# Filler transposes on the tensor engine during the start-up phase, written to a scratch part of a PSUM bank

A Trainium2 kernel in raw Bass, reviewed for correctness before it was run.

## The reference

~~~python
import numpy as np
import jax
import jax.numpy as jnp
def _softmax(x, axis=-1):
    return jax.nn.softmax(x, axis=axis)
def _gelu(x):
    return jax.nn.gelu(x, approximate=True)
def _silu(x):
    return jax.nn.silu(x)
def _sigmoid(x):
    return jax.nn.sigmoid(x)
def _layernorm(x, axis=-1, eps=1e-05):
    m = jnp.mean(x, axis=axis, keepdims=True)
    v = jnp.var(x, axis=axis, keepdims=True)
    return (x - m) / jnp.sqrt(v + eps)
def _scatter_add(tgt, idx, src, axis=0):
    return tgt.at[idx].add(src)
def _segment_sum(src, seg, n):
    return jax.ops.segment_sum(src, seg, n)
kernel_name = 'mk_recurrent_d1_jaxref_r8_319757'
def setup_inputs(seed: int=0):
    np.random.seed(seed)
    _w = jnp.asarray
    def _L0_attn_setup():
        import jax, jax.numpy as jnp
        import numpy as np
        D_MODEL = 128
        N_SCALES = 2
        R_MIN, R_MAX = (0.9, 0.999)
        TH_MIN, TH_MAX = (0.01, 1.0)
        B, S, D_IN = (4, 512, 128)
        D_PER = D_MODEL // N_SCALES
        def _scan_op(q_i, q_j):
            a_i, b_i = q_i
            a_j, b_j = q_j
            return (a_i * a_j, a_j * b_i + b_j)
        key = jax.random.key(seed)
        ks = jax.random.split(key, 16)
        scale = 1.0 / np.sqrt(D_IN)
        inp = {'x': jax.random.normal(ks[0], (B, S, D_IN), jnp.float32)}
        k = 1
        for i in range(N_SCALES):
            inp[f'W_re{i}'] = jax.random.normal(ks[k], (D_IN, D_PER), jnp.float32) * scale
            k += 1
            inp[f'b_re{i}'] = jnp.zeros((D_PER,), jnp.float32)
            inp[f'W_im{i}'] = jax.random.normal(ks[k], (D_IN, D_PER), jnp.float32) * scale
            k += 1
            inp[f'b_im{i}'] = jnp.zeros((D_PER,), jnp.float32)
        inp['W_gate'] = jax.random.normal(ks[k], (D_MODEL, D_MODEL), jnp.float32) * (1.0 / np.sqrt(D_MODEL))
        inp['b_gate'] = jnp.zeros((D_MODEL,), jnp.float32)
        return inp
    _L0_attn_in = _L0_attn_setup()
    def _L0_ffn_setup():
        import jax, jax.numpy as jnp
        import numpy as np
        B, T, D = (1, 128, 128)
        E, S, H = (8, 2, 512)
        key = jax.random.key(seed)
        kx, kg, k1, k2, k3 = jax.random.split(key, 5)
        X = jax.random.normal(kx, (B, T, D), jnp.float32)
        Wg = jax.random.normal(kg, (D, E), jnp.float32) * 0.02
        bg = jnp.zeros((E,), jnp.float32)
        W1 = jax.random.normal(k1, (E, D, H), jnp.float32) * 0.02
        W3 = jax.random.normal(k3, (E, D, H), jnp.float32) * 0.02
        W2 = jax.random.normal(k2, (E, H, D), jnp.float32) * 0.02
        return {'X': X, 'Wg': Wg, 'bg': bg, 'W1': W1, 'W2': W2, 'W3': W3}
    _L0_ffn_in = _L0_ffn_setup()
    _d = {'L0_attn_x': _L0_attn_in['x'], 'L0_attn_W_re0': _L0_attn_in['W_re0'], 'L0_attn_b_re0': _L0_attn_in['b_re0'], 'L0_attn_W_im0': _L0_attn_in['W_im0'], 'L0_attn_b_im0': _L0_attn_in['b_im0'], 'L0_attn_W_re1': _L0_attn_in['W_re1'], 'L0_attn_b_re1': _L0_attn_in['b_re1'], 'L0_attn_W_im1': _L0_attn_in['W_im1'], 'L0_attn_b_im1': _L0_attn_in['b_im1'], 'L0_attn_W_gate': _L0_attn_in['W_gate'], 'L0_attn_b_gate': _L0_attn_in['b_gate'], 'L0_ffn_Wg': _L0_ffn_in['Wg'], 'L0_ffn_bg': _L0_ffn_in['bg'], 'L0_ffn_W1': _L0_ffn_in['W1'], 'L0_ffn_W2': _L0_ffn_in['W2'], 'L0_ffn_W3': _L0_ffn_in['W3']}
    _x0 = _d['L0_attn_x']
    _d['L0_attn_x'] = jax.random.normal(jax.random.fold_in(jax.random.key(seed), 1), (16, 256, 128), dtype=_x0.dtype)
    del _x0
    return _d
def reference(L0_attn_x, L0_attn_W_re0, L0_attn_b_re0, L0_attn_W_im0, L0_attn_b_im0, L0_attn_W_re1, L0_attn_b_re1, L0_attn_W_im1, L0_attn_b_im1, L0_attn_W_gate, L0_attn_b_gate, L0_ffn_Wg, L0_ffn_bg, L0_ffn_W1, L0_ffn_W2, L0_ffn_W3):
    def _L0_attn_ref(x, W_re0, b_re0, W_im0, b_im0, W_re1, b_re1, W_im1, b_im1, W_gate, b_gate):
        import jax, jax.numpy as jnp
        import numpy as np
        D_MODEL = 128
        N_SCALES = 2
        R_MIN, R_MAX = (0.9, 0.999)
        TH_MIN, TH_MAX = (0.01, 1.0)
        B, S, D_IN = (4, 512, 128)
        D_PER = D_MODEL // N_SCALES
        def _scan_op(q_i, q_j):
            a_i, b_i = q_i
            a_j, b_j = q_j
            return (a_i * a_j, a_j * b_i + b_j)
        r_vals = np.linspace(R_MAX, R_MIN, N_SCALES)
        th_vals = np.linspace(TH_MIN, TH_MAX, N_SCALES)
        Ws = [(W_re0, b_re0, W_im0, b_im0), (W_re1, b_re1, W_im1, b_im1)]
        h_scales = []
        for i in range(N_SCALES):
            r = float(r_vals[i])
            theta = float(th_vals[i])
            a_c = np.complex64(r * np.exp(1j * theta))
            W_re, b_re, W_im, b_im = Ws[i]
            b = (x @ W_re + b_re + 1j * (x @ W_im + b_im)).astype(jnp.complex64) * (1.0 - r)
            a = jnp.full(b.shape, a_c, dtype=jnp.complex64)
            _, h = jax.lax.associative_scan(_scan_op, (a, b), axis=1)
            h_scales.append(h.real)
        h = jnp.concatenate(h_scales, axis=-1)
        gate = jax.nn.sigmoid(h @ W_gate + b_gate)
        return gate * h
    def _L0_ffn_ref(X, Wg, bg, W1, W2, W3):
        import jax, jax.numpy as jnp
        import numpy as np
        B, T, D = (1, 128, 128)
        E, S, H = (8, 2, 512)
        logits = jnp.einsum('btd,de->bte', X, Wg) + bg
        topv, topi = jax.lax.top_k(logits, S)
        w = jax.nn.softmax(topv, axis=-1)
        xs = X[:, :, None, :] * w[..., None]
        out = X
        for e in range(E):
            h = jax.nn.silu(jnp.einsum('btsd,dh->btsh', xs, W1[e])) * jnp.einsum('btsd,dh->btsh', xs, W3[e])
            y = jnp.einsum('btsh,hd->btsd', h, W2[e])
            mask = (topi == e)[..., None]
            out = out + jnp.where(mask, y, 0.0).sum(axis=2)
        return out
    x = L0_attn_x
    xn = _layernorm(x, axis=-1)
    s = _L0_attn_ref(xn, L0_attn_W_re0, L0_attn_b_re0, L0_attn_W_im0, L0_attn_b_im0, L0_attn_W_re1, L0_attn_b_re1, L0_attn_W_im1, L0_attn_b_im1, L0_attn_W_gate, L0_attn_b_gate)
    g = _silu(_L0_ffn_ref(xn, L0_ffn_Wg, L0_ffn_bg, L0_ffn_W1, L0_ffn_W2, L0_ffn_W3))
    x = x + s * g
    return x
_drawn_inputs = setup_inputs
def setup_inputs(seed=0):
    import zlib
    import numpy as np
    out = dict(_drawn_inputs(seed))
    spreads = {'L0_attn_b_re0': (0.0, 0.8),
     'L0_attn_b_im0': (0.0, 0.8),
     'L0_attn_b_re1': (0.0, 0.8),
     'L0_attn_b_im1': (0.0, 0.8),
     'L0_attn_b_gate': (0.0, 0.8),
     'L0_ffn_bg': (0.0, 0.8)}
    factors = {'L0_attn_W_re0': 8.0,
     'L0_attn_W_im0': 8.0,
     'L0_attn_W_gate': 8.0,
     'L0_ffn_Wg': 8.0,
     'L0_ffn_W1': 8.0,
     'L0_ffn_W2': 8.0,
     'L0_ffn_W3': 8.0}
    for name, (base, spread) in spreads.items():
        noise = np.random.default_rng([zlib.crc32(name.encode()), seed]).standard_normal(out[name].shape)
        drawn = base * np.exp(spread * noise) if base else spread * noise
        out[name] = jnp.asarray(drawn.astype(out[name].dtype))
    for name, factor in factors.items():
        out[name] = (out[name] * factor).astype(out[name].dtype)
    return out
~~~

## The kernel before

This version passed the check below.

Parts that the change does not touch are left out, as marked.

~~~python
from contextlib import ExitStack
import numpy as np
import concourse.bass as bass
import concourse.mybir as mybir
F32 = mybir.dt.float32
F32R = mybir.dt.float32r
BF16 = mybir.dt.bfloat16
I32 = mybir.dt.int32
U32 = mybir.dt.uint32
ALU = mybir.AluOpType
ACT = mybir.ActivationFunctionType
X = mybir.AxisListType.X
P = 128
B, S, D = 16, 256, 128
TOK = B * S
NT = TOK // P
E, K, HID = 8, 2, 512
NC = HID // P
SC = 2
DP = D // SC
UW = 2 * SC * DP
GT = 8
NG = NT // GT
GB = GT // 2
HT4 = GT // 2
ROWS = K * GT
ROW = D + 1
REG = TOK + 2 * P
IDLE = E * REG
CT = 4
CHUNKS = NT // CT
EC = 3 * NC
EW = EC * P
DUMP = K * TOK
EPS = 1e-5
LOWEST = -3.0e38
R_VALS = np.linspace(0.999, 0.9, SC)
TH_VALS = np.linspace(0.01, 1.0, SC)
MOST = K * TOK // P + E - 1
SURE = [-(-(K * GT * P * (g + 1) - E * (P - 1)) // P) for g in range(NG - 1)]
FULL = [min(n, 34) for n in SURE]
PAIRS, REST = (MOST - FULL[-1] - (E - 1)) // 2, E
PHASE = [b - a for a, b in zip([0] + FULL, FULL)] + [PAIRS, REST]
WIDTH = [1] * (NG - 1) + [2, 1]
OPENS = [sum(PHASE[:g]) for g in range(NG + 1)]
UNITS = [w for n, w in zip(PHASE, WIDTH) for _ in range(n)]
J = len(UNITS)
TILE = [sum(UNITS[:j]) for j in range(J)]
TILES = sum(UNITS)
TURN, YB = 12, 8
FIRST_PAIR, WEIGHTS = OPENS[NG - 1], 3
def phase_of(j):
    return max(g for g in range(NG + 1) if OPENS[g] <= j)
def mixing_tables():
    blocks = np.zeros((P, SC, 2, 2, P), np.float64)
    sums = np.zeros((2, SC, S), np.float64)
    lag = np.arange(P)[None, :] - np.arange(P)[:, None]
    for i in range(SC):
        a = complex(np.complex64(float(R_VALS[i]) * np.exp(1j * float(TH_VALS[i]))))
        powers = float(np.float32(1.0 - float(R_VALS[i]))) * np.exp(np.log(a) * np.arange(S))
        for part, f in enumerate((powers.real, -powers.imag)):
            blocks[:, i, part, 0] = np.where(lag >= 0, f[np.maximum(lag, 0)], 0.0)
            blocks[:, i, part, 1] = f[lag + P]
            sums[part, i] = np.cumsum(f)
    return blocks.reshape(P, -1).astype(np.float32), sums.reshape(2, -1).astype(np.float32)
STEPS = {
    0: (("turn", 0),), 1: (("gate", 0),), 2: (("back", 0),), 3: (("project", 1, 0),), 4: (("project", 1, 2),),
    5: (("tokens", 2, 0),), 6: (("mix", 1, 0), ("tokens", 2, 1)), 7: (("logits", 2), ("mix", 1, 1)),
    9: (("turn", 1),), 10: (("places", 2), ("gate", 1)), 11: (("back", 1),), 12: (("count", 2),),
    13: (("project", 2, 0),), 14: (("project", 2, 2),), 15: (("mix", 2, 0),), 16: (("tokens", 3, 0),),
    17: (("mix", 2, 1), ("tokens", 3, 1)), 18: (("logits", 3),), 20: (("turn", 2),), 21: (("places", 3), ("gate", 2)),
    22: (("back", 2),), 23: (("count", 3),), 24: (("project", 3, 0),), 25: (("project", 3, 2),),
    27: (("mix", 3, 0),), 28: (("mix", 3, 1),), 30: (("turn", 3),), 31: (("gate", 3),), 32: (("back", 3),),
}
STATS_AT = {2: 0, 3: 10}
NORM_AT = {2: 4, 3: 14}
ROUTE_AT = {2: 8, 3: 19}
ROWS_AT = {2: 11, 3: 22}
SCATTER_AT = {2: 12, 3: 23}
PLAN_AT = {1: 3, 2: 14, 3: 25, 4: 31}
REST_AT = {0: 0, 1: 7, 2: 18, 3: 29}
ROWS_EACH, SCATTER_EACH, EACH = 2, 2, 2
HALF = ROWS // 2
ROUTE_STEPS, PLAN_STEPS, REST_STEPS = 20, 16, 6
CHOSEN, PAUSE = 17, 14
Y_EARLY = 3
WARM = 52
SPLIT, LAID = (0, 1, 2, 4, 3, 6), (5, 7)
PLACE = (0, 1, 2, 3, 0, 1, 2, 0)
X_LOAD_AT, XN_STORE_AT = {3: 8}, {2: 8, 3: 18}
TAIL_AT = {52: 0, 53: 1, 54: 2, 55: 3}
def steps_after(t):
    return STEPS.get(t, ())
def sent_down(j):
    if UNITS[j] == 1:
        return [j - 1] if j and UNITS[j - 1] == 2 else [j - 2] if j > 1 and UNITS[j - 2] == 1 else []
    return [j - 2, j - 1] if UNITS[j - 1] == 1 else [j - 1]
def build(nc, x, w_re0, b_re0, w_im0, b_im0, w_re1, b_re1, w_im1, b_im1, w_gate, b_gate,
          w_g, b_g, w1, w2, w3, mix, mix_sums, out):
    rows_dram = nc.dram_tensor("rows_dram", (IDLE + 2 * P, ROW), F32).ap()
    y_dram = nc.dram_tensor("y_dram", (K * TOK, D), F32).ap()
    xn_dram = nc.dram_tensor("xn_dram", (TOK, D), F32).ap()
    x_tiles = x.rearrange("b (h p) d -> p (b h) d", p=P)
    out_tiles = out.rearrange("b (h p) d -> p (b h) d", p=P)
    xn_tiles = xn_dram.rearrange("(p n) d -> p n d", p=P)
    y_tiles = y_dram.rearrange("(s p n) d -> p s n d", p=P, s=K)
    w_proj, b_proj = (w_re0, w_im0, w_re1, w_im1), (b_re0, b_im0, b_re1, b_im1)
    ctx = ExitStack()
    with ctx:
        def sb(name, shape, dt):
            return ctx.enter_context(nc.sbuf_tensor(name, shape, dt))
        def sem(name):
            return ctx.enter_context(nc.semaphore(name))
        ew = sb("ew", [P, E * EC, 2, P], F32R)
        pair = ew[:].rearrange("p c s d -> p (c s d)")[:, 0:K * NT * D].bitcast(F32).rearrange(
            "p (s n d) -> p s n d", s=K, d=D)
        stage = sb("stage", [P, 2 * EW], F32)
        silu = stage[:, 0:2 * HID].rearrange("p (k w) -> p k w", k=2)
        hid = stage[:, 2 * HID:4 * HID].rearrange("p (k w) -> p k w", k=2)
        y = stage[:, 4 * HID:6 * HID].rearrange("p (k d) -> p k d", d=D)
        pair_sum = stage[:, 0:4 * HID].rearrange("p (k w) -> p k w", w=HID)
        silu2 = stage[:, 4 * HID:6 * HID].rearrange("p (k w) -> p k w", w=HID)
        WB = 4
        gated = sb("gated", [P, NT, D], F32)
        early = sb("early", [P, NT, D], F32)
        x_in_sb, h, x_all = early[:, 2 * GT:3 * GT], early[:, 3 * GT:4 * GT], early[:]
        xn = [early[:, GT * k:GT * (k + 1)] for k in range(2)]
        x_of = [x_in_sb, xn[1], x_in_sb, x_in_sb]
        u = sb("u", [P, 2, GT, UW], F32R)
        u_hi, u_lo = u[:, 0], u[:, 1]
        ht_hi, ht_lo = (u[:, s, 0:HT4].rearrange("p (h i) d -> p h (i d)", h=2) for s in range(2))
        xn_all = u[:].rearrange("p s i d -> p (s i d)").bitcast(F32).rearrange("p (n d) -> p n d", d=D)
        tanh_t = gated[:].rearrange("p (n i) d -> p n (i d)", i=HT4)
        ident = sb("ident", [P, P], F32)
        minus_r = sb("minus_r", [P, P], F32R)
        ones_bf = sb("ones_bf", [P, P], BF16)
        before = sb("before", [P, P], BF16)
        first_key = sb("first_key", [P, E], F32)
        region = sb("region", [P, E], F32)
        keep_sum = sb("keep_sum", [P, E, GT + 1], F32)
        half_power = sb("half_power", [P, GT], F32)
        pad_row = sb("pad_row", [P, ROW], F32)
        PW = UW + E
        proj_hi, proj_lo = sb("proj_hi", [P, UW], F32R), sb("proj_lo", [P, UW], F32R)
        route_hi_lo = sb("route_hi_lo", [P, 2 * E], F32R)
        gate_hi, gate_lo = sb("gate_hi", [P, D], F32R), sb("gate_lo", [P, D], F32R)
        gbias, g_bias = sb("gbias", [P, 1], F32), sb("g_bias", [P, E], F32)
        mix_hi_lo = sb("mix", [P, 2, SC * 4 * P], F32R)
        mix_hi, mix_lo = mix_hi_lo[:, 0], mix_hi_lo[:, 1]
        h_bias = sb("h_bias", [P, 2, D], F32)
        tables = gated[:].rearrange("p i d -> p (i d)")
        ew_raw = [stage[:, 0:EW], stage[:, EW:2 * EW], tables[:, NT * D - EW:],
                  early[:, 2 * GT:4 * GT].rearrange("p i d -> p (i d)")[:, 0:EW]]
        ones, tables = tables[:, 0:P], tables[:, P:]
        mix_raw, tables = tables[:, 0:SC * 4 * P], tables[:, SC * 4 * P:]
        proj_raw, tables = tables[:, 0:PW], tables[:, PW:]
        gate_raw, tables = tables[:, 0:D], tables[:, D:]
        sums, tables = tables[0:2, 0:SC * S], tables[:, SC * S:]
        pbias, gbias_raw = tables[0:2, 0:D], tables[:, D:D + 1]
        stats = sb("stats", [P, GT, 6], F32)
        moments = sb("moments", [P, 2, GT, 2], F32)
        var_eps, rstd, nmr = (sb(n, [P, GT], F32) for n in ("var_eps", "rstd", "nmr"))
        xt_hi_lo = sb("xt", [P, 2, 2, HT4 * P], F32R)
        xt_hi, xt_lo = xt_hi_lo[:, 0], xt_hi_lo[:, 1]
        rows = sb("rows", [P, ROWS, ROW], F32)
        NW = 2 * NC * 2 * P
        standing = [u[:, s].rearrange("p i d -> p (i d)") for s in range(2)] + [
            mix_hi_lo[:].rearrange("p s d -> p (s d)")]
        slot_row = sb("slot_row", [P, 2, ROWS], U32)
        logits, logits2 = sb("logits", [P, GT, E], F32), sb("logits2", [P, GT, E], F32)
        key = sb("key", [P, 2, GT, E], F32)
        chosen = sb("chosen", [P, K, GT, E], F32)
        best, best_key = sb("best", [P, K, GT], F32), sb("best_key", [P, K, GT], F32)
        gap, turn_w = sb("gap", [P, GT], F32), sb("turn_w", [P, GT], F32)
        weight = sb("weight", [P, K, GT], F32)
        mask, prefix = sb("mask", [P, E, GT + 1], BF16), sb("prefix", [P, E, GT + 1], BF16)
        position = sb("position", [P, E, GT], F32)
        picked = sb("picked", [P, K, GT, E], F32)
        NMAX = max(PHASE)
        plan = sb("plan", [1, 2 * J + E], I32)
        steps = sb("steps", [1, NMAX], F32)
        count, avail, tile_end, jump, used, taken, hop = (
            sb(n, [1, E], F32) for n in ("count", "avail", "tile_end", "jump", "used", "taken", "hop"))
        base = sb("base", [1, 1], F32)
        padded, tiles_i, left_i, units_i = (sb(n, [1, E], I32) for n in ("padded", "tiles_i", "left_i", "units_i"))
        passed = sb("passed", [1, NMAX, E], F32)
        plan_f, plan_g = sb("plan_f", [1, 2, NMAX], F32), sb("plan_g", [1, NMAX], F32)
        row = sb("row", [P, TURN, ROW], F32)
        rt_hi, rt_lo = sb("row_t_hi", [P, 2 * P], F32R), sb("row_t_lo", [P, 2 * P], F32R)
        hid_t = sb("hid_t", [P, 4, HID], F32R)
        hid_t_lo = xt_hi_lo[:].rearrange("p s h d -> p (s h) d")
        banks = [ctx.enter_context(nc.psum_tensor(f"bank{i}", [P, 512], F32)) for i in range(8)]
        y_bank, rt_bank = banks[3], banks[4][:, 0:2 * P]
        xt_bank = [(banks[6], banks[0]), (banks[6], banks[7]), (banks[7], banks[7]), (banks[7], banks[7])]
        route_bank = [banks[4]] + [banks[7]] * (NG - 1)
        logits_at = [b[:, 0:2 * GT * E] for b in route_bank]
        pos_at = [b[:, 2 * GT * E:3 * GT * E] for b in route_bank]
        count_at = [b[:, 3 * GT * E:3 * GT * E + E] for b in route_bank]
        h_bank = ht_bank = gate_bank = banks[5:7]
        u_bank = [banks[0:4]] + [(banks[5], banks[6], banks[5], banks[6])] * (NG - 1)
        PAIRS = (2, 3, 0, 1)
        consts_in, proj_in, mix_in = sem("consts_in"), sem("proj_in"), sem("mix_in")
        filled, made = sem("filled"), sem("made")
        split_hi, split_lo = sem("split_hi"), sem("split_lo")
        mix_hi_done, mix_lo_done = sem("mix_hi_done"), sem("mix_lo_done")
        hb_ready, hb_done = sem("hb_ready"), sem("hb_done")
        x_first, x_in = sem("x_first"), [sem(f"x_in{k}") for k in range(2)]
        w_in = [sem(f"w_in{k}") for k in range(WB)]
        w_hi_done, w_lo_done = sem("w_hi_done"), sem("w_lo_done")
        w_hi_laid, lay_ready, w_laid = sem("w_hi_laid"), sem("lay_ready"), sem("w_laid")
        xn_out = [sem(f"xn_out{k}") for k in range(2)]
        stats_done, moments_done, var_done = sem("stats_done"), sem("moments_done"), sem("var_done")
        rstd_done, nmr_done = sem("rstd_done"), sem("nmr_done")
        xn_done = [sem(f"xn_done{k}") for k in range(2)]
        xt_ready, xt_hi_done, xt_lo_done = sem("xt_ready"), sem("xt_hi_done"), sem("xt_lo_done")
        logits_ready, route = sem("logits_ready"), sem("route")
        gap_done, turn_w_done, weight_done = sem("gap_done"), sem("turn_w_done"), sem("weight_done")
        prefix_done, pos_ready, idx_done = sem("prefix_done"), sem("pos_ready"), sem("idx_done")
# ... lines 219 to 239 left out
        N_CONSTS = 8
        PARTS = len(TAIL_AT)
        PART = NT // PARTS
# ... lines 243 to 246 left out
        def turning(j):
            n = UNITS[:j].count(2) % 2
            return banks[2 * n], banks[2 - 2 * n]
        def bank_of(j, half):
            return turning(j)[0] if half else banks[1]
        def hidden(j, half):
            t = TILE[j] + half
# ... lines 254 to 374 left out
        def _(pool):
            pool.memset(ones, 1.0).then_inc(filled, 1)
            pool.memset(half_power[:], -0.5).then_inc(filled, 1)
            pool.wait_ge(filled, 2)
            pool.affine_select(out=ident[:], in_=ones, compare_op=ALU.is_equal, fill=0.0, base=0,
                               pattern=[[-1, P]], channel_multiplier=1).then_inc(made, 1)
            def inverse_deviation(q):
# ... lines 382 to 458 left out
        def _(act):
# ... lines 460 to 471 left out
            def weights_laid(e):
                for m in range(3):
                    act.wait_ge(lay_ready, 3 * LAID.index(e) + m + 1)
                    at = e * EC + m * NC
                    act.activation(ew[:, at:at + NC, 1], banks[m][:].rearrange("p (c d) -> p c d", c=NC),
                                   ACT.Copy).then_inc(w_laid, 1)
            def normed(q, half):
# ... lines 479 to 517 left out
            def other_tables_hi():
                act.wait_ge(consts_in, 16 * N_CONSTS)
                act.activation(gate_hi[:], gate_raw, ACT.Copy).then_inc(split_hi, 1)
                act.wait_ge(made, 1)
                act.activation(minus_r[:], ident[:], ACT.Copy, scale=-1.0).then_inc(split_hi, 1)
                act.wait_ge(mix_in, 16)
                act.activation(mix_hi, mix_raw, ACT.Copy).then_inc(mix_hi_done, 1)
# ... lines 525 to 618 left out
            for c in range(CHUNKS):
                act.wait_ge(sum_ready, c + 1)
                if c >= 2:
                    act.wait_ge(prod_done, c - 1)
                act.activation(silu2[:, c % 2], banks[c][:], ACT.Silu).then_inc(silu2_done, 1)
        @block.vector
        def _(dve):
# ... lines 626 to 937 left out
            for j in range(J):
# ... lines 939 to 941 left out
                spread(t)
                if UNITS[j] == 2:
                    multiplied(t, bank_of(j, 0), bank_of(j, 0)[:])
                    small_step(t, 0)
                    if alone:
                        hidden_lo(j - 1)
                    small_step(t, 1)
                    for step in steps_after(t):
                        after_step(*step)
                    small_step(t, 2)
                    small_step(t, 3)
                    spread(t + 1)
                    multiplied(t + 1, bank_of(j, 1), bank_of(j, 1)[:])
                    small_step(t + 1, 0)
                    row_lo(j + 1)
                    small_step(t + 1, 1)
                    if alone:
                        results(j - 2)
                    hidden_lo(j)
                else:
                    multiplied(t, banks[1], hid[:, t % 2])
                    small_step(t, 0)
                    if j + 1 < J:
                        row_lo(j + 1)
                    small_step(t, 1)
                    if alone:
                        hidden_lo(j - 1)
                t += UNITS[j] - 1
                small_step(t, 2)
                for d in sent_down(j)[alone and UNITS[j] == 2:]:
                    results(d)
                small_step(t, 3)
            hidden_lo(J - 1)
            results(J - 2)
            results(J - 1)
            def pair_added(c):
                dve.wait_ge(pair_in[c], 16)
                dve.tensor_tensor(pair_sum[:, c // 2], chunk_of(pair[:, 0], c), chunk_of(pair[:, 1], c), ALU.add
                                  ).then_inc(pair_sum_done, 1)
            dve.wait_ge(tail_in, 32 * PARTS)
            for c in range(CHUNKS):
                if c % 2 == 0:
                    pair_added(c + 1)
                dve.wait_ge(silu2_done, c + 1)
                dve.scalar_tensor_tensor(out=chunk_of(gated, c), in0=silu2[:, c % 2], scalar=0.5,
                                         in1=chunk_of(gated, c), op0=ALU.mult, op1=ALU.mult).then_inc(prod_done, 1)
                dve.wait_ge(prod_done, c + 1)
                dve.tensor_tensor(chunk_of(gated, c), chunk_of(gated, c), chunk_of(x_all, c), ALU.add
                                  ).then_inc(res_done, 1)
        @block.tensor
        def _(pe):
            def product(to, lhs, rhs, first=True, last=True):
                (a_hi, a_lo), (b_hi, b_lo) = lhs, rhs
                pe.matmul(to, a_hi, b_hi, start=first, stop=False, skip_group_check=True)
                pe.matmul(to, a_hi, b_lo, start=False, stop=False, skip_group_check=True)
                return pe.matmul(to, a_lo, b_hi, start=False, stop=last, skip_group_check=True)
            def tokens_t(q, half):
                pe.wait_ge(xn_done[half], HT4 * (q + 1))
                if q:
                    pe.wait_ge(xt_lo_done, 2 * q + (half if q > 1 else 0))
                if q > 1:
                    pe.wait_ge(idx_done, q)
                    pe.wait_ge(count_seen, q)
                for i in range(HT4):
                    t = pe.transpose(xt_bank[q][half][:, i * P:(i + 1) * P], xn[q % 2][:, half * HT4 + i], ident[:])
                t.then_inc(xt_ready, 1)
            def group_logits(q):
                if q == 0:
                    pe.wait_ge(split_lo, 1)
                pe.wait_ge(xt_lo_done, 2 * q + 2)
                for i in range(GT):
                    half, at = i // HT4, (i % HT4) * P
                    to = logits_at[q][:, 2 * i * E:2 * (i + 1) * E]
                    pe.matmul(to, xt_hi[:, half, at:at + P], route_hi_lo[:], start=True, stop=False,
                              skip_group_check=True)
                    mm = pe.matmul(to[:, 0:E], xt_lo[:, half, at:at + P], route_hi_lo[:, 0:E], start=False,
                                   stop=True, skip_group_check=True)
                mm.then_inc(logits_ready, 1)
            def places(q):
                pe.wait_ge(prefix_done, q + 1)
                to = pos_at[q].rearrange("p (e i) -> p e i", e=E)
                pe.matmul(to, before[:], mask[:, :, 1:GT + 1], start=True, stop=False, skip_group_check=True)
                pe.matmul(to, ones_bf[:], prefix[:, :, 0:GT], start=False, stop=True, skip_group_check=True
                          ).then_inc(pos_ready, 1)
            def count_rows(q):
                pe.wait_ge(carry_done, q + 1)
                pe.matmul(count_at[q], ones_bf[:], mask[:, :, 0], start=True, stop=True, skip_group_check=True
                          ).then_inc(count_ready, 1)
            def projection(q, first):
                if q == 0:
                    pe.wait_ge(split_lo, 2)
                for n in range(first, first + 2):
                    p = PAIRS[n]
                    if q and n < 2:
                        pe.wait_ge(gated_done, 2 * (q - 1) + n + 1)
                    elif q:
                        pe.wait_ge(u_lo_done, NC * q + n - 1)
                    for i in (2 * p, 2 * p + 1):
                        half, at = i // HT4, (i % HT4) * P
                        mm = product(u_bank[q][n][:, (i % 2) * UW:(i % 2 + 1) * UW],
                                     (xt_hi[:, half, at:at + P], xt_lo[:, half, at:at + P]),
                                     (proj_hi[:], proj_lo[:]))
                    mm.then_inc(u_ready, 1)
            def bias_of_h():
                pe.wait_ge(consts_in, 16 * N_CONSTS)
                for tb in range(2):
                    for i in range(SC):
                        mm = pe.matmul(h_bank[0][:, tb * D + i * DP:tb * D + (i + 1) * DP],
                                       sums[:, i * S + tb * P:i * S + (tb + 1) * P],
                                       pbias[:, i * DP:(i + 1) * DP], start=True, stop=True)
                mm.then_inc(hb_ready, 1)
            def mixing(q, tb):
                if q == 0 and tb == 0:
                    pe.wait_ge(mix_lo_done, 1)
                    pe.wait_ge(hb_done, 1)
                if q == 0 and tb == 1:
                    pe.wait_ge(xt_lo_done, 4)
                pe.wait_ge(u_lo_done, (q + 1) * NC)
                halves = [(0, 1), (1, 0)] if tb else [(0, 0)]
                for i in range(SC):
                    to = h_bank[tb][:].rearrange("p (b s c) -> p b s c", b=GB, s=SC)[:, :, i]
                    terms = [(src, blk, part) for src, blk in halves for part in range(2)]
                    for n, (src, blk, part) in enumerate(terms):
                        at = ((i * 2 + part) * 2 + blk) * P
                        col = (i * 2 + part) * DP
                        v = [t.rearrange("p (b t) c -> p t b c", t=2)[:, src, :, col:col + DP]
                             for t in (u_hi, u_lo)]
                        mm = product(to, (mix_hi[:, at:at + P], mix_lo[:, at:at + P]), v,
                                     n == 0, n == len(terms) - 1)
                mm.then_inc(h_ready, 1)
            def h_t(q):
                pe.wait_ge(h_done, q * 2 + 2)
                for half in range(2):
                    for i in range(HT4):
                        t = pe.transpose(ht_bank[half][:, i * P:(i + 1) * P], h[:, half * HT4 + i], ident[:])
                    t.then_inc(ht_ready, 1)
            def gate(q):
                if q == 0:
                    pe.wait_ge(split_lo, 4)
                for half in range(2):
                    pe.wait_ge(ht_lo_done, q * 2 + half + 1)
                    product(gate_bank[half][:], (gate_hi[:], gate_lo[:]), (ht_hi[:, half], ht_lo[:, half])
                            ).then_inc(gate_ready, 1)
            def tanh_back(q):
                for half in range(2):
                    pe.wait_ge(tanh_done, q * 2 + half + 1)
                    for i in range(HT4):
                        t = pe.transpose(gate_bank[half][:, i * P:(i + 1) * P],
                                         tanh_t[:, 2 * q + half, i * P:(i + 1) * P], ident[:])
                    t.then_inc(tanh_ready, 1)
            def step(name, q, *part):
                if name == "tokens":
                    tokens_t(q, *part)
                elif name == "logits":
                    group_logits(q)
                elif name == "places":
                    places(q)
                elif name == "count":
                    count_rows(q)
                elif name == "project":
                    projection(q, *part)
                elif name == "mix":
                    mixing(q, *part)
                elif name == "turn":
                    h_t(q)
                elif name == "gate":
                    gate(q)
                elif name == "back":
                    tanh_back(q)
            def low_parts(e):
                n = LAID.index(e)
                pe.wait_ge(w_hi_laid, n + 1)
                if n == 0:
                    pe.wait_ge(u_lo_done, NC)
                    pe.wait_ge(split_hi, 4)
                else:
                    pe.wait_ge(w_laid, 3 * n)
                for m in range(3):
                    pe.matmul(banks[m][:], ident[:], ew_raw[PLACE[e]][:, m * HID:(m + 1) * HID], start=True, stop=False,
                              skip_group_check=True)
                    at = e * EC + m * NC
                    pe.matmul(banks[m][:].rearrange("p (c d) -> p c d", c=NC), minus_r[:], ew[:, at:at + NC, 0],
                              start=False, stop=True, skip_group_check=True).then_inc(lay_ready, 1)
            pe.wait_ge(made, 1)
            for n in range(WARM):
                pe.transpose(banks[3][:, 0:P], ident[:], ident[:])
            tokens_t(0, 0)
            tokens_t(0, 1)
            bias_of_h()
            group_logits(0)
            projection(0, 0)
            pe.wait_ge(made, 9)
            places(0)
            count_rows(0)
            projection(0, 2)
            tokens_t(1, 0)
            tokens_t(1, 1)
            group_logits(1)
            mixing(0, 0)
            mixing(0, 1)
            places(1)
            low_parts(5)
            count_rows(1)
            low_parts(7)
            def transpose_row(j):
                pe.wait_ge(row_in[TILE[j] % TURN], 16 * row_turn(j) + 16)
                if j:
                    pe.wait_ge(rt_lo_done, j)
                else:
                    pe.wait_ge(count_seen, 1)
                for i in range(UNITS[j]):
                    mm = pe.transpose(rt_bank[:, i * P:(i + 1) * P], row[:, TILE[j] % TURN + i, 0:D], ident[:])
                mm.then_inc(rt_ready, 1)
            def chunks(col, c):
                w = flat[:, bass.ds(col + 2 * c * P, 2 * NC * P)].rearrange("p (c s d) -> p c s d", s=2, d=P)
                return w[:, :, 0], w[:, :, 1]
            def second_bank_free(j):
                if j and UNITS[j - 1] == 1:
                    pe.wait_ge(hid_done, TILE[j])
                elif j:
                    pe.wait_ge(hidt_lo_done, TILE[j] - 1)
            def up(j, col):
                a_bank = turning(j)[0]
                if j:
                    pe.wait_ge(silu_done, TILE[j])
                for c, bank, ready in ((0, a_bank, a_ready), (NC, banks[1], c_ready)):
                    if c:
                        second_bank_free(j)
                    hi, lo = chunks(col, c)
                    to = bank[:].rearrange("p (c d) -> p c d", c=NC)
                    pe.matmul(to, rt_hi[:, 0:P], hi, start=True, stop=False)
                    pe.matmul(to, rt_lo[:, 0:P], hi, start=False, stop=False)
                    pe.matmul(to, rt_hi[:, 0:P], lo, start=False, stop=True).then_inc(ready, 1)
            def up_turned(w, first, bank):
                for i in range(2):
                    hi, lo = (w[:, (2 * (first + i) + s) * P:(2 * (first + i) + s + 1) * P] for s in range(2))
                    to = bank[:, i * 2 * P:(i + 1) * 2 * P]
                    pe.matmul(to, hi, rt_hi[:], start=True, stop=False, skip_group_check=True)
                    pe.matmul(to, hi, rt_lo[:], start=False, stop=False, skip_group_check=True)
                    mm = pe.matmul(to, lo, rt_hi[:], start=False, stop=True, skip_group_check=True)
                return mm
            def up_half(j, half):
                t, p = TILE[j], j - FIRST_PAIR
                w = standing[p % WEIGHTS]
                first, third = turning(j)
                if half == 0:
                    pe.wait_ge(standing_in[p % WEIGHTS], p // WEIGHTS * 16 + 16)
                    pe.wait_ge(silu_done, t)
                    up_turned(w, 0, first).then_inc(a_ready, 1)
                    second_bank_free(j)
                    up_turned(w, NC, banks[1]).then_inc(c_ready, 1)
                else:
                    pe.wait_ge(hidt_lo_done, t)
                    up_turned(w, 2, third).then_inc(a_ready, 1)
                    pe.wait_ge(silu_done, t + 1)
                    up_turned(w, NC + 2, first).then_inc(c_ready, 1)
            def transpose_hidden(j):
                t, bank = TILE[j], turning(j)[1]
                pe.wait_ge(hid_done, t + 1)
                pe.wait_ge(hidt_lo_done, t)
                for c in range(NC):
                    mm = pe.transpose(bank[:, c * P:(c + 1) * P], hid[:, t % 2, c * P:(c + 1) * P], ident[:])
                mm.then_inc(hidt_ready, 1)
            def down(j, col):
                n = UNITS[j]
                pe.wait_ge(hidt_lo_done, TILE[j] + n)
                if j:
                    pe.wait_ge(y_done, j)
                w = [flat[:, bass.ds(col + 2 * (2 * NC + c) * P, 2 * P)] for c in range(NC)]
                for i in range(n):
                    to = y_bank[:, i * 2 * D:(i + 1) * 2 * D]
                    for c in range(NC):
                        hi, lo = hidden(j, c // 2 if n == 2 else 0)
                        at = (c % 2 * 2 + i if n == 2 else c) * P
                        pe.matmul(to, hi[:, at:at + P], w[c], start=(c == 0), stop=False, skip_group_check=True)
                        mm = pe.matmul(to[:, 0:D], lo[:, at:at + P], w[c][:, 0:D], start=False,
                                       stop=(c == NC - 1), skip_group_check=True)
                mm.then_inc(y_ready, 1)
            pe.wait_ge(u_lo_done, NC)
            transpose_row(0)
            pe.wait_ge(w_lo_done, E - len(LAID))
            pe.wait_ge(w_laid, 3 * len(LAID))
            columns = []
            def column(j):
                columns.extend(loaded(mybir.EngineType.PE, J + j, 1, (E - 1) * 2 * EW))
            for j in range(J):
                t, alone, follows = TILE[j], j and UNITS[j - 1] == 1, j + 1 < J and j + 1 not in OPENS
                if j in OPENS:
                    pe.wait_ge(planned, 2 * (phase_of(j) + 1) + (phase_of(j) >= NG - 1))
                    column(j)
                pe.wait_ge(rt_lo_done, j + 1)
                if UNITS[j] == 2:
                    up_half(j, 0)
                    if alone:
                        transpose_hidden(j - 1)
                    for s in steps_after(t):
                        step(*s)
                    up_half(j, 1)
                    t += 1
                else:
                    up(j, columns[j])
                if follows:
                    column(j + 1)
                    transpose_row(j + 1)
                if UNITS[j] == 1 and alone:
                    transpose_hidden(j - 1)
                for d in sent_down(j):
                    down(d, columns[d])
                if j + 1 in OPENS:
                    transpose_row(j + 1)
                for s in steps_after(t):
                    step(*s)
            transpose_hidden(J - 1)
            down(J - 2, columns[J - 2])
            down(J - 1, columns[J - 1])
            def lay(values, c, first=False, last=False):
                return pe.matmul(banks[c][:], ident[:], values, start=first, stop=last, skip_group_check=True)
            pe.wait_ge(y_done, J)
            pe.wait_ge(gated_done, 2 * NG)
            pe.wait_ge(tail_in, 32 * PARTS)
            for c in range(CHUNKS):
                lay(chunk_of(xn_all, c), c, first=True)
            for c in range(CHUNKS):
                if c % 2:
                    pe.wait_ge(pair_sum_done, c // 2 + 1)
                    lay(pair_sum[:, c // 2], c, last=True).then_inc(sum_ready, 1)
                else:
                    pe.wait_ge(pair_in[c], 16)
                    lay(chunk_of(pair[:, 0], c), c)
                    lay(chunk_of(pair[:, 1], c), c, last=True).then_inc(sum_ready, 1)
_INS = ["L0_attn_x", "L0_attn_W_re0", "L0_attn_b_re0", "L0_attn_W_im0", "L0_attn_b_im0", "L0_attn_W_re1",
        "L0_attn_b_re1", "L0_attn_W_im1", "L0_attn_b_im1", "L0_attn_W_gate", "L0_attn_b_gate", "L0_ffn_Wg",
        "L0_ffn_bg", "L0_ffn_W1", "L0_ffn_W2", "L0_ffn_W3"]
def kernel(**inputs):
# ... lines 1276 to 1281 left out
    args = [nc.dram_tensor(name, a.shape, mybir.dt.from_np(a.dtype), kind="ExternalInput").ap()
            for name, a in arrays.items()]
    args.append(nc.dram_tensor("out", (B, S, D), F32, kind="ExternalOutput").ap())
# ... lines 1285 to 1288 left out
~~~

## The change

The change keeps TensorE active through the waits of the prologue, so that its clock stays at the full rate until the expert loop begins. A helper `busy(n)` issues `n` dummy transposes of the identity into the last quarter of bank 4, whose columns no other code uses during the prologue. The old warm-up loop is expressed through the same helper. Five further bursts, sized by `BUSY`, are placed where the engine would otherwise wait for normalisation, routing or splitting.

~~~diff
--- before.py
+++ after.py
@@ -84,8 +84,9 @@
 ROUTE_STEPS, PLAN_STEPS, REST_STEPS = 20, 16, 6
 CHOSEN, PAUSE = 17, 14
 Y_EARLY = 3
 WARM = 52
+BUSY = (9, 14, 12, 22, 30)
 SPLIT, LAID = (0, 1, 2, 4, 3, 6), (5, 7)
 PLACE = (0, 1, 2, 3, 0, 1, 2, 0)
 X_LOAD_AT, XN_STORE_AT = {3: 8}, {2: 8, 3: 18}
 TAIL_AT = {52: 0, 53: 1, 54: 2, 55: 3}
@@ -1068,8 +1069,11 @@
                              for t in (u_hi, u_lo)]
                         mm = product(to, (mix_hi[:, at:at + P], mix_lo[:, at:at + P]), v,
                                      n == 0, n == len(terms) - 1)
                 mm.then_inc(h_ready, 1)
+            def busy(n):
+                for _ in range(n):
+                    pe.transpose(banks[4][:, 3 * P:4 * P], ident[:], ident[:])
             def h_t(q):
                 pe.wait_ge(h_done, q * 2 + 2)
                 for half in range(2):
                     for i in range(HT4):
@@ -1122,27 +1126,31 @@
                     at = e * EC + m * NC
                     pe.matmul(banks[m][:].rearrange("p (c d) -> p c d", c=NC), minus_r[:], ew[:, at:at + NC, 0],
                               start=False, stop=True, skip_group_check=True).then_inc(lay_ready, 1)
             pe.wait_ge(made, 1)
-            for n in range(WARM):
-                pe.transpose(banks[3][:, 0:P], ident[:], ident[:])
+            busy(WARM)
             tokens_t(0, 0)
             tokens_t(0, 1)
+            busy(BUSY[0])
             bias_of_h()
             group_logits(0)
             projection(0, 0)
+            busy(BUSY[1])
             pe.wait_ge(made, 9)
             places(0)
             count_rows(0)
             projection(0, 2)
             tokens_t(1, 0)
             tokens_t(1, 1)
+            busy(BUSY[2])
             group_logits(1)
+            busy(BUSY[3])
             mixing(0, 0)
             mixing(0, 1)
             places(1)
             low_parts(5)
             count_rows(1)
+            busy(BUSY[4])
             low_parts(7)
             def transpose_row(j):
                 pe.wait_ge(row_in[TILE[j] % TURN], 16 * row_turn(j) + 16)
                 if j:
~~~

## The check

The check is the build for the chip, then a run in the instruction-level simulator with its race detector on. The run must end, and the outputs must be finite and agree with the reference within bounds. The ways it can end:

A. it passes
B. a data race: two accesses to the same memory (SBUF, PSUM or DRAM) that nothing orders, a PSUM bank conflict among them
C. a semaphore race: a wait that different increments can meet, or an increment or clear that is not ordered with a wait and can change what the wait sees
D. deadlock or hang: instructions wait on each other for ever, whether the build finds the cycle, the simulator stops, or the run times out
E. NaN or inf turns up in an output or on the way
F. wrong values: finite, but they differ from the reference by more than the check allows
G. a read of memory that was never written or still holds another tile's data, or an access out of bounds
H. the build refuses the kernel: no space, an operand or instruction that the hardware rules do not allow, or a check of the builder such as low-precision accumulation
I. the chip stops the program with an error

## The review, before the run

**What changes.** Only the PE stream changes. It gains 87 transposes, and the 52 warm-up transposes move from `banks[3][:, 0:P]` to `banks[4][:, 3 * P:4 * P]`. No semaphore is added, no increment is attached to a filler, and no wait is altered.

**Semaphores and deadlock.** `busy` neither waits nor increments, so every count stays as in the version that passed. The fillers only delay PE, and nothing waits on them. Safe.

**Source operand.** `ident` is read after `pe.wait_ge(made, 1)`, which precedes the first `busy`. Later code also reads `ident` as a constant. Safe.

**Shapes and bounds.** The target is columns 384 to 511 of a 512-column fp32 bank, on 128 partitions. The fp32 transpose has the same form as the old warm-up. Safe.

**Bytes in bank 4.**
- `rt_bank` is columns 0–255.
- `logits_at[0]` is 0–127, since 2·GT·E = 128.
- `pos_at[0]` is 128–191.
- `count_at[0]` is 192–199.
- The fillers use 384–511, so no byte is shared with these and no value is overwritten.

**Accumulation bits.** A starting write clears the bits of the whole bank, so an open group in bank 4 would be broken. Each pair in `group_logits(0)` and `places(0)` is issued back to back. `count_rows(0)` is a single matmul. No burst falls inside a group. `transpose_row` already put plain transposes into this bank after those groups, so the group check should not object. Values stay right.

**Bank 4 as a bank.** This is the doubtful place. The Trainium skill's page on PSUM states that two engines touching the same bank and 32-partition quadrant collide even at disjoint columns. It says accesses must be ordered by bank and quadrant, not by address.

Before the change, each PE write to bank 4 during start-up after `group_logits(0)` had a guard:
- `places(0)` waits `prefix_done` ≥ 1, so the routing side has finished with the logits.
- `count_rows(0)` waits `carry_done` ≥ 1. Its producer is in omitted lines.
- `transpose_row(0)` waits `count_seen` ≥ 1.

Routing for later groups goes to bank 7, although bank 4 has 256 columns beyond `rt_bank`. That choice fits a design that separates engines by bank.

The new bursts have no such guard. In order:
- `busy(BUSY[0])` runs before `group_logits(0)`. Bank 4 has no reader yet, so it is safe, as is `busy(WARM)`.
- `busy(BUSY[1])` is 14 transposes after `group_logits(0)` and `projection(0, 0)`. `mm.then_inc(logits_ready, 1)` has released the reader of `logits_at[0]`. `projection(0, 0)` waits only `split_lo` ≥ 2, a table split rather than the logits read. The first wait that implies the logits were consumed is `prefix_done` in `places(0)`, after the burst. Nothing orders the read of columns 0–127 with the write of 384–511, on all four quadrants.
- `busy(BUSY[2])`, `busy(BUSY[3])` and `busy(BUSY[4])` add 64 transposes after `pos_ready` and `count_ready` were raised. The guard for the count, `count_seen` ≥ 1, is first waited on in `transpose_row(0)`, after all of them. No wait on PE therefore closes the `count_at[0]` read before them. The `pos_at[0]` read depends on where `carry_done` is raised.

A detector that compares only bytes would see nothing here. One that judges actual overlap in time might miss `BUSY[1]`, because the twelve matmuls of `projection(0, 0)` come first. One that checks PSUM by bank and ordering must report it.

**Other banks.** Bank 3 loses its warm-up writer before `projection(0, 2)`. The remaining banks are untouched.

**Numerics.** The filler result is never read, so outputs are unchanged if the run ends.

**Least trust.** `busy(BUSY[1])` against the read of `logits_at[0]` in the same bank.

Chances: A 0.36, B 0.57, C 0.01, D 0.01, E 0.01, F 0.01, G 0.01, H 0.01, I 0.01.

Forecast: B

## The result

The version failed with a data race.

~~~text
PsumBankConflict: PSUM bank conflict (core 0): DVE READ(bank4) and the earlier PE WRITE(bank4) both use PSUM bank 4, partitions 0-31, and nothing orders them: the earlier instruction is PE instruction #107 and engine DVE is only synchronized with PE instructions through #89. Two engines may not access one 2048-byte PSUM bank within the same 32-partition quadrant at the same time, reads included and whether or not their bytes overlap (here partitions 0-127 on PE and 0-127 on DVE): the bank is one single-ported RAM per partition and the hardware does not arbitrate. On trn2 the NEFF runs to completion and NRT reports TRAINIUM_NC_ERROR_TYPE_PSUM_COLLISION (NRT_EXEC_COMPLETED_WITH_ERR, code 1004), a colliding read can return corrupted data and a colliding Activation or DVE write is mostly dropped; measured for every pairing of a PE write, an Activation read or write and a DVE read or write in one block, clean across quadrants and across banks. Order the two with a semaphore wait, or put them on different banks. (neuron-cc's scheduler fences such pairs, in a pass concourse does not run; Tile serializes the accesses to each PSUM bank.)
Prior Instruction I-3676 :  PE Matmult out=[dt.float32@bank4_set+384:[[512, 128], [1, 128]]] in=[dt.float32@ident_set:[[128, 128], [1, 128]], dt.float32@ident_set:[[128, 128], [1, 128]]] start_tensor_calc=True stop_tensor_calc=True is_transpose=True tile_size=(128, 128) tile_position=(0, 0) 
Current Instruction I-2288 : DVE TensorTensor wait:S[logits_ready]>=1 out=[dt.float32@logits_set:[[64, 128], [1, 64]]] in=[dt.float32@bank4_set:[[512, 128], [16, 8], [1, 8]], dt.float32@g_bias_set:[[8, 128], [0, 8], [1, 8]]] op=AluOpType.add  update:S[route]++1
~~~

## The repair

A later version passed the same check. Against the failing version:

~~~diff
--- before.py
+++ after.py
@@ -1064,21 +1064,21 @@
                     terms = [(src, blk, part) for src, blk in halves for part in range(2)]
                     for n, (src, blk, part) in enumerate(terms):
                         at = ((i * 2 + part) * 2 + blk) * P
                         col = (i * 2 + part) * DP
                         v = [t.rearrange("p (b t) c -> p t b c", t=2)[:, src, :, col:col + DP]
                              for t in (u_hi, u_lo)]
                         mm = product(to, (mix_hi[:, at:at + P], mix_lo[:, at:at + P]), v,
                                      n == 0, n == len(terms) - 1)
                 mm.then_inc(h_ready, 1)
-            def busy(n):
+            def busy(n, bank):
                 for _ in range(n):
-                    pe.transpose(banks[4][:, 3 * P:4 * P], ident[:], ident[:])
+                    pe.transpose(bank[:, 0:P], ident[:], ident[:])
             def h_t(q):
                 pe.wait_ge(h_done, q * 2 + 2)
                 for half in range(2):
                     for i in range(HT4):
                         t = pe.transpose(ht_bank[half][:, i * P:(i + 1) * P], h[:, half * HT4 + i], ident[:])
                     t.then_inc(ht_ready, 1)
             def gate(q):
                 if q == 0:
                     pe.wait_ge(split_lo, 4)
@@ -1121,41 +1121,42 @@
                 else:
                     pe.wait_ge(w_laid, 3 * n)
                 for m in range(3):
                     pe.matmul(banks[m][:], ident[:], ew_raw[PLACE[e]][:, m * HID:(m + 1) * HID], start=True, stop=False,
                               skip_group_check=True)
                     at = e * EC + m * NC
                     pe.matmul(banks[m][:].rearrange("p (c d) -> p c d", c=NC), minus_r[:], ew[:, at:at + NC, 0],
                               start=False, stop=True, skip_group_check=True).then_inc(lay_ready, 1)
             pe.wait_ge(made, 1)
-            busy(WARM)
+            busy(WARM, banks[3])
             tokens_t(0, 0)
             tokens_t(0, 1)
-            busy(BUSY[0])
+            busy(BUSY[0], banks[3])
             bias_of_h()
             group_logits(0)
             projection(0, 0)
-            busy(BUSY[1])
+            busy(BUSY[1], banks[3])
             pe.wait_ge(made, 9)
             places(0)
             count_rows(0)
             projection(0, 2)
             tokens_t(1, 0)
             tokens_t(1, 1)
-            busy(BUSY[2])
+            pe.wait_ge(hb_done, 1)
+            busy(BUSY[2], banks[5])
             group_logits(1)
-            busy(BUSY[3])
+            busy(BUSY[3], banks[5])
             mixing(0, 0)
             mixing(0, 1)
             places(1)
             low_parts(5)
             count_rows(1)
-            busy(BUSY[4])
+            busy(BUSY[4], banks[3])
             low_parts(7)
             def transpose_row(j):
                 pe.wait_ge(row_in[TILE[j] % TURN], 16 * row_turn(j) + 16)
                 if j:
                     pe.wait_ge(rt_lo_done, j)
                 else:
                     pe.wait_ge(count_seen, 1)
                 for i in range(UNITS[j]):
                     mm = pe.transpose(rt_bank[:, i * P:(i + 1) * P], row[:, TILE[j] % TURN + i, 0:D], ident[:])
~~~

## Why

**The fault.** The failing version sent every filler to one place: `pe.transpose(banks[4][:, 3 * P:4 * P], ident[:], ident[:])`. Columns 384 to 511 hold nobody's data during the prologue, but bank 4 is also `route_bank[0]`. The logits of group 0 lie in its columns 0 to 127. A filler there needs the same ordering against the bank's readers as a write to the logits themselves.

`busy(BUSY[1])` stands after `group_logits(0)` and `projection(0, 0)`, and before `places(0)`. When it runs, `mm.then_inc(logits_ready, 1)` has already released the DVE reader. Between that increment and the burst, PE waits only on `split_lo` in `projection(0, 0)`. The first later wait that follows the logits on the routing side is `pe.wait_ge(prefix_done, q + 1)` in `places(0)`, after the burst.

**The numbers.** Counting PE matmuls and transposes from one, without the waits:
- 52 warm-up, 8 in `tokens_t(0, ·)`, 9 in `BUSY[0]`, 4 in `bias_of_h`, 16 in `group_logits(0)`: the last is number 89.
- 12 in `projection(0, 0)`: numbers 90 to 101.
- 14 in `BUSY[1]`: numbers 102 to 115.

This fits the message. DVE "is only synchronized with PE instructions through #89", the matmul that raises `logits_ready`. PE #107 is then the sixth filler of `BUSY[1]`. The printed instructions agree: a transpose of `ident` into `bank4_set+384`, and a DVE add of bank 4 and `g_bias` that waits for `S[logits_ready]>=1`. The order was: the logits are finished, PE goes on through the projection into the fillers, and DVE reaches its read afterwards.

**The repair.** The lines that remove the reported conflict are the new `bank` argument and `busy(BUSY[1], banks[3])`. Bank 3 is `u_bank[0][3]`, first used by `projection(0, 2)`, which comes later. Until then it has no reader. This is a cure, because the two engines no longer share a bank.

The move from columns 384–511 to `bank[:, 0:P]` is not what cures it. The bank matters, not the column.

The other bursts were not reported:
- `WARM` and `BUSY[0]` precede the first release of a bank 4 reader, so they play no part. `WARM` returns to its old bank.
- `BUSY[2]`, `BUSY[3]` and `BUSY[4]` follow `count_rows(0)`. They may have had the same weakness against the reader of `count_at[0]`: PE waits on `count_seen` for group 0 only in `transpose_row(0)`. Whether a wait in between, such as `xt_lo_done` in `group_logits(1)` or `prefix_done` and `carry_done` for group 1, already covered that read for the bursts after it depends on lines left out. The run stopped before showing this.
- `BUSY[2]` and `BUSY[3]` now use bank 5, which `bias_of_h` had written for another engine. Hence the new `pe.wait_ge(hb_done, 1)`. `mixing(0, 0)`, the bank's next writer, already needed that wait.
- `BUSY[4]` uses bank 3 again. By then `low_parts(5)` has waited for `u_lo_done` to reach `NC`, so group 0's projection output has been taken. `low_parts` itself writes only banks 0 to 2.

The whole repaired version passed. Moving `BUSY[1]` alone was not run.

**Not settled.** Why #107 is named and not another filler is not shown. Whether the read of `pos_at[0]` was also exposed depends on lines left out. How far the later bursts would have been reported is not run.

## On a chip

It can do harm on a chip. The Trainium skill's page "PSUM — Partial Sum Buffer" reports that a TensorE write and a VectorE read in one bank and quadrant at the same time raise PSUM_COLLISION even at disjoint columns, and that a colliding read mostly returns wrong data; here that would be the logits that decide the routing. Whether the two accesses would truly overlap in time on hardware is not shown.

## The review in hindsight

The review was right, and it named the burst and the reader. The deciding step was to treat bank 4 as a bank after finding no shared byte, and then to look for a wait between `logits_ready` and the fillers. It found that `projection(0, 0)` "waits only `split_lo` ≥ 2" and that `prefix_done` comes "after the burst". The message names the same pair. Its further statement that no wait on PE closes the `count_at[0]` read before the later bursts depends on lines left out and was not tested.

Its real weakness was confidence. It left 0.36 on a pass, and the doubts it gave were about the detector: one that "compares only bytes", and one "that judges actual overlap in time might miss `BUSY[1]`, because the twelve matmuls of `projection(0, 0)` come first". The second assumed DVE would read promptly. The message reports a lack of ordering, and the read in fact came after the sixth filler. The missing wait was already enough, since the definition of the race includes PSUM bank conflicts.

## What to carry to other kernels

When filler or warm-up work is given scratch space in PSUM, look for a bank in which no other engine has an outstanding read or write, and check also that no accumulation group is open there, since a starting write clears the bank's accumulation bits; unused columns in a busy bank are not free space. For each place where the filler is issued, list which reads of that bank earlier increments have released, and find the wait on the issuing engine that closes each one. A helper safe at the head of a kernel must be checked again at every later call, as one fixed target was safe before the logits and not after.
